# A change to a kernel

A Trainium2 kernel in Tile for eight cores. Each change is traced through the code before it is run; then its result is given, and at the end why.

## The inputs

From the reference program:

~~~python
kernel_name = 'mk_seq_preln_d1_jaxref_r4_1f2186'
~~~

The reference program's inputs, by name, type and shape, before any split over the cores:

~~~text
L0_attn_x: bfloat16 [1, 4096, 512]
L0_attn_A_log: bfloat16 [512, 16]
L0_attn_D: bfloat16 [512]
L0_attn_x_proj_w: bfloat16 [160, 512]
L0_attn_dt_proj_w: bfloat16 [512, 128]
L0_attn_dt_proj_b: bfloat16 [512]
L0_ffn_router_logits: bfloat16 [512, 8]
L0_ffn_gating_einsum: bfloat16 [8, 2, 512, 512]
L0_ffn_linear: bfloat16 [8, 512, 512]
L0_ffn_per_expert_scale: bfloat16 [8]
L0_ffn_router_scale: bfloat16 [512]
~~~

## The kernel

This version passes the check below. Parts that the changes do not touch are left out, as marked.

~~~python
import concourse.tile as tile
import concourse.bass as bass
from concourse import mybir
F32 = mybir.dt.float32
BF = mybir.dt.bfloat16
OP = mybir.AluOpType
AF = mybir.ActivationFunctionType
AX = mybir.AxisListType
ET = mybir.EngineType
G = [list(range(8))]
MESH = ("core_a", "core_b", "hbm")
CH = [128, 128, 128, 128]
NC = len(CH)
SLOT = 64
LIMIT = SLOT
WPRE = 1
WARM = 14
BASE = [8 * sum(CH[:c]) for c in range(NC)]
def input_shard_spec():
    return {
        "L0_attn_A_log": (MESH, None),
        "L0_ffn_gating_einsum": (MESH, None, None, None),
    }
def kernel(tc, ins, outs):
# ... lines 25 to 28 left out
    dld = [nc.dram_tensor(f"dld{c}", [64, 8, n], F32) for c, n in enumerate(CH)]
    bcd = [nc.dram_tensor(f"bcd{c}", [32, 8, n], F32) for c, n in enumerate(CH)]
    rud = [nc.dram_tensor(f"rud{c}", [128, 8, n], BF) for c, n in enumerate(CH)]
    yrd = [nc.dram_tensor(f"yrd{c}", [n, 8, 64], F32) for c, n in enumerate(CH[:-1])]
    ogd = [nc.dram_tensor(f"ogd{c}", [8, n, 512], BF) for c, n in enumerate(CH)]
    with tc.sbuf_pool(name="w", bufs=1) as W, tc.sbuf_pool(name="sc", bufs=2) as A:
        early_cm = tc.sbuf_pool(name="early", bufs=1)
        E = early_cm.__enter__()
        xbs = {}
        wx = E.tile([128, 512], BF, name="wx")
        wbc = E.tile([32, 512], BF, name="wbc")
        wdt = E.tile([128, 4, 128], BF, name="wdt")
        bt = W.tile([128, 2, 64], BF, name="bt")
        gl = E.tile([128, 8, 512], BF, name="gl")
        dbc = W.tile([128, 512], BF, name="dbc")
        alog = E.tile([8, 128], BF, name="alog")
        rw = E.tile([128, 4, 8], BF, name="rw")
        rs = E.tile([4, 128], BF, name="rs")
        pes = W.tile([128, 8], BF, name="pes")
        def ldx(c):
            n = CH[c]
            xbs[c] = E.tile([128, 512], BF, name=f"xb{c}") if c in (0, 2) else A.tile([128, 512], BF, name="xb")
            nc.sync.dma_start(out=xbs[c][0:n], in_=x[0, bass.ds(pid * n + BASE[c], n), :])
# ... lines 52 to 65 left out
        nc.sync.dma_start(out=rs[:], in_=ins["L0_ffn_router_scale"].rearrange("(a p) -> a p", p=128))
        nc.sync.dma_start(out=pes[:], in_=ins["L0_ffn_per_expert_scale"][:].partition_broadcast(128))
        nhalf = W.tile([128, 1], F32, name="nhalf")
        idb = W.tile([128, 128], BF, name="idb")
        idf = W.tile([128, 128], F32, name="idf")
        seld = W.tile([128, 8, 128], BF, name="seld")
        idd = W.tile([128, 2, 128], BF, name="idd")
        sel32 = W.tile([128, 4, 32], F32, name="sel32")
        before = W.tile([128, 128], BF, name="before")
        ones1 = W.tile([128, 1], BF, name="ones1")
        base1 = W.tile([128, 8], F32, name="base1")
        slots = W.tile([128, 512], mybir.dt.float16, name="slots")
        nc.vector.memset(nhalf[:], -0.5)
        kw = dict(allow_small_or_imprecise_dtypes=True)
        it = E.tile([128, 128], F32, name="it")
        it3 = E.tile([128, 8, 8, 16], BF, name="it3")
        it2 = E.tile([128, 2, 2, 64], F32, name="it2")
        it5 = E.tile([128, 4, 32], F32, name="it5")
        t1 = E.tile([128, 1024], BF, name="t1")
        t2 = it
        pre = W.tile([128, 1], F32, name="pre")
        def consts1():
            nc.scalar.activation(pre[:], nhalf[:], AF.Softplus)
            nc.gpsimd.iota(it[:], pattern=[[-1, 128]], base=0, channel_multiplier=1, **kw)
            nc.gpsimd.iota(it3[:], pattern=[[-8, 8], [-1, 8], [0, 16]], base=0, channel_multiplier=1, **kw)
            nc.gpsimd.iota(it2[:], pattern=[[-64, 2], [0, 2], [-1, 64]], base=0, channel_multiplier=1, **kw)
            nc.gpsimd.iota(it5[:], pattern=[[128, 4], [-16, 32]], base=0, channel_multiplier=1, **kw)
            nc.vector.tensor_scalar(idf[:], it[:], 0.0, None, OP.is_equal)
            nc.vector.tensor_copy(idb[:], idf[:])
            nc.vector.tensor_scalar(before[:], it[:], 0.0, None, OP.is_lt)
            nc.vector.memset(ones1[:], 1.0)
            nc.gpsimd.iota(base1[:], pattern=[[SLOT, 8]], base=1, channel_multiplier=0, **kw)
            nc.gpsimd.iota(slots[:], pattern=[[1, 512]], base=1, channel_multiplier=0, **kw)
            i3 = it3[:].rearrange("p a b c -> p (a b c)")
            nc.vector.tensor_scalar(t1[:], i3, 0.0, None, OP.is_equal)
            nc.vector.scalar_tensor_tensor(seld[:].rearrange("p a b -> p (a b)"), i3, 64.0, t1[:], OP.is_equal, OP.add)
        def consts2():
            nc.vector.tensor_scalar(idd[:], it2[:].rearrange("p a b c -> p a (b c)"), 0.0, None, OP.is_equal)
            i5 = it5[:].rearrange("p a b -> p (a b)")
            nc.vector.tensor_scalar(t2[:], i5, 0.0, None, OP.is_ge)
            nc.vector.scalar_tensor_tensor(sel32[:].rearrange("p a b -> p (a b)"), i5, 15.0, t2[:], OP.is_le, OP.mult)
        wxT = W.tile([128, 4, 128], BF, name="wxT")
        wbcT = W.tile([128, 4, 32], BF, name="wbcT")
        wdtT = W.tile([128, 8, 2, 64], BF, name="wdtT")
        asc = W.tile([128, 8], F32, name="asc")
        rwf = W.tile([128, 4, 8], F32, name="rwf")
        wg = W.tile([128, 8, 4, 1024], BF, name="wg")
        hlast = W.tile([128, 8], F32, name="hlast")
        rec0 = E.tile([128, 8, 2 * CH[0]], BF, name="rec0")
        yrl = W.tile([128, 8, 64], F32, name="yrl")
        shared = [d[:] for d in dld + bcd + rud + yrd + ogd] + [wg[:].rearrange("p r a h -> p (r a h)"), rec0[:].rearrange("p a b -> p (a b)"), yrl[:].rearrange("p a b -> p (a b)")]
        cc_cm = tc.collective(replica_groups=G, shared_outs=shared, sems=5 * NC + 4)
        cc = cc_cm.__enter__()
        sems = list(cc.sems)
        def exchange(dst, src, **kw):
            sem = sems.pop()
            inc = cc.remote_dma_broadcast_einops(dst, src, remote_sem=sem, **kw)
            cc.wait_inc(sem, inc, acquire=[dst])
        A2A = dict(rearrange="R P S F -> S P R F")
        AG = dict(repeat="R p f -> S p R f")
        with tc.psum_pool(name="qps", bufs=1) as Q:
            def bank(tag, shape, dt=F32):
                return Q.tile(shape, dt, name=tag, bufs=2 if tag == "gp" else 1)
            xds, recus, BCs = {}, {}, {}
            def prologue(c):
                n = CH[c]
                def ps(shape, dt=F32):
                    return bank("acc", shape, dt)
                yield R("DVE", .8, [("xd", 0)])
                st = A.tile([128, 6], F32, name="st")
                mv = A.tile([128, 2], F32, name="mv")
                rstd = A.tile([128, 1], F32, name="rstd")
                xc = xbs[c][0:n]
                nc.vector.bn_stats(st[0:n], xc)
                nc.vector.bn_aggr(mv[0:n], st[0:n])
                nc.vector.tensor_scalar(rstd[0:n], mv[0:n, 1:2], 1e-5, None, OP.add)
                yield R("Pool", .5)
                nc.gpsimd.tensor_tensor(rstd[0:n], rstd[0:n], nhalf[0:n], OP.pow)
                yield R("DVE", .5)
                u = A.tile([128, 512], F32, name="u", bufs=1)
                uh = A.tile([128, 512], BF, name="uh", bufs=1)
                ul = A.tile([128, 512], BF, name="ul", bufs=1)
                nc.vector.tensor_scalar(u[0:n], xc, mv[0:n, 0:1], rstd[0:n], OP.subtract, OP.mult)
                yield R("ACT", .52)
                nc.scalar.copy(uh[0:n], u[0:n])
                uT = A.tile([128, 4, 2, n], BF, name="uT", bufs=1)
                def tr(k, src):
                    tp = ps([128, 4, n], BF)
                    for a in range(4):
                        nc.tensor.transpose(tp[:, a, :], src[0:n, a * 128:(a + 1) * 128], idb[0:n, 0:n])
                    return tp
                yield R("PE", .3, acq=["acc"])
# ... lines 158 to 160 left out
                rel("acc")
                yield R("Pool", 1.1)
                nc.gpsimd.tensor_sub(ul[0:n], u[0:n], uh[0:n])
                yield R("PE", .3, acq=["acc"])
                tp = tr(1, ul)
# ... lines 166 to 168 left out
                def proj(dst, w):
                    for k in range(2):
                        for a in range(4):
                            nc.tensor.matmul(dst[:], w[:, a, :], uT[:, a, k, :], start=(a + k == 0), stop=(a + k == 4))
# ... lines 173 to 176 left out
                drh = A.tile([128, n], BF, name="drh", bufs=1)
                drl = A.tile([128, n], BF, name="drl", bufs=1)
                nc.scalar.copy(drh[:], ps_r[:])
                yield R("DVE", .2)
                nc.vector.tensor_sub(drl[:], ps_r[:], drh[:])
                rel("acc")
# ... lines 183 to 186 left out
                paybc = A.tile([32, n], F32, name="paybc", bufs=1)
# ... lines 188 to 191 left out
                sp = A.tile([128, 8, n], F32, name="sp", bufs=1)
                payu = A.tile([128, 8, n], BF, name="payu", bufs=1)
# ... lines 194 to 228 left out
                xd = A.tile([128, 512], F32, name="xd", bufs=3)
# ... lines 230 to 232 left out
            def pro01(c, extra):
# ... lines 234 to 236 left out
                st = A.tile([128, 6], F32, name="st")
                mv = A.tile([128, 2], F32, name="mv")
                rstd = A.tile([128, 1], F32, name="rstd")
# ... lines 240 to 246 left out
                u = A.tile([128, 512], F32, name=("u", "u2", "u2T")[c], bufs=1)
                uh = A.tile([128, 512], BF, name="ob" if c == 1 else "uh", bufs=1)
                ul = A.tile([128, 512], BF, name="u2b" if c == 1 else "ul", bufs=2 if c == 1 else 1)
# ... lines 250 to 253 left out
                uT = A.tile([128, 4, 2, n], BF, name="yt" if c == 1 else "uT", bufs=1)
                def tr(tag, src):
                    tp = bank(tag, [128, 4, n], BF)
                    for a in range(4):
                        nc.tensor.transpose(tp[:, a, :], src[0:n, a * 128:(a + 1) * 128], idb[0:n, 0:n])
                    return tp
# ... lines 260 to 268 left out
                def proj(dst, w):
                    for k in range(2):
                        for a in range(4):
                            nc.tensor.matmul(dst[:], w[:, a, :], uT[:, a, k, :], start=(a + k == 0), stop=(a + k == 4))
# ... lines 273 to 275 left out
                drh = A.tile([128, n], BF, name="drh", bufs=1) if c != 1 else A.tile([128, n], BF, name="ge")
                drl = A.tile([128, n], BF, name="drl", bufs=1) if c != 1 else A.tile([128, n], BF, name="ub")
                nc.scalar.copy(drh[:], ps_r[:])
                def pum(pu, hf):
                    for i in range(4):
                        s = 4 * hf + i
                        for k in range(2):
                            nc.tensor.matmul(pu[:, i, :], idd[:, s % 2, :], uT[:, s // 2, k, :], start=(k == 0), stop=(k == 1))
                def dt(tag, hf):
                    p = bank(tag, [128, 4, n])
                    for i in range(4):
                        s = 4 * hf + i
                        nc.tensor.matmul(p[:, i, :], bt[:].rearrange("p a b -> p (a b)"), idb[:, s:s + 1].broadcast_to([128, n]), start=True, stop=False)
                        lw = wdtT[:, s].rearrange("p a b -> p (a b)")
                        nc.tensor.matmul(p[:, i, :], lw, drh[:], start=False, stop=False)
                        nc.tensor.matmul(p[:, i, :], lw, drl[:], start=False, stop=True)
                    return p
# ... lines 293 to 295 left out
                else:
                    pu2 = Q.tile([128, 8, n], F32, name="du")
# ... lines 298 to 304 left out
                sp = A.tile([128, 8, n], F32, name="sp", bufs=1) if c != 1 else A.tile([128, 8, n], F32, name="Y", bufs=3)
                du = A.tile([128, 8, n], F32, name="Y", bufs=3)
                pay = A.tile([128, 8, 2, n], BF, name="X", bufs=5)
# ... lines 308 to 328 left out
                paybc = A.tile([32, n], F32, name="paybc", bufs=1) if c != 1 else A.tile([32, n], F32, name="ac")
# ... lines 330 to 343 left out
                xd = A.tile([128, 512], F32, name="xd", bufs=3)
# ... lines 345 to 348 left out
            def ldbc(c):
                T = 8 * CH[c]
                r = []
                if c:
                    recus[c] = A.tile([128, 8, CH[c]], BF, name="recu")
                    nc.sync.dma_start(out=recus[c][:], in_=rud[c][:])
                for k in range(2):
                    t = A.tile([128, T], F32, name="Bq" if k == 0 else "Cq")
                    nc.sync.dma_start(out=t[:], in_=bcd[c][16 * k:16 * k + 16].rearrange("p r t -> p (r t)").unsqueeze(0).broadcast_to([8, 16, T]))
                    r.append(t)
                BCs[c] = r
            sm = {}
            def wprep1():
                tq = Q.tile([128, 2048], BF, name="du")
                sm[0] = tq
                for a in range(4):
                    nc.tensor.transpose(tq[:, a * 128:(a + 1) * 128], wx[:, a * 128:(a + 1) * 128], idb[:])
                for a in range(4):
                    nc.tensor.transpose(tq[:, 512 + a * 128:512 + (a + 1) * 128], wdt[:, a, :], idb[:])
                for a in range(4):
                    nc.tensor.transpose(tq[:, 1024 + a * 32:1024 + (a + 1) * 32], wbc[:, a * 128:(a + 1) * 128], idb[0:32, 0:32])
                nc.tensor.transpose(tq[:, 1152:1160], alog[:], idb[0:8, 0:8])
            rsT = E.tile([128, 4], F32, name="rsT")
            alT = E.tile([128, 8], F32, name="alT")
            def wprep2():
                tq = sm[0]
                nc.scalar.copy(wxT[:].rearrange("p a b -> p (a b)"), tq[:, 0:512])
                for k in range(2):
                    nc.vector.tensor_copy(wdtT[:, :, k, :], tq[:, 512:1024].rearrange("p (s d) -> p s d", s=8))
                nc.vector.tensor_copy(wbcT[:].rearrange("p a b -> p (a b)"), tq[:, 1024:1152])
                nc.vector.tensor_copy(alT[:], tq[:, 1152:1160])
            def wprep3():
                tr_ = bank("tk", [128, 4], BF)
                nc.tensor.transpose(tr_[:], rs[:], idb[0:4, 0:4])
                nc.vector.tensor_scalar(rsT[:], tr_[:], float(512.0 ** -0.5), None, OP.mult)
                nc.scalar.activation(asc[:], alT[:], AF.Exp)
                nc.vector.tensor_scalar(asc[:], asc[:], -1.0, None, OP.mult)
                for a in range(4):
                    nc.vector.tensor_scalar(rwf[:, a, :], rw[:, a, :], rsT[:, a:a + 1], None, OP.mult)
            wgT = E.tile([128, 4, 1024], BF, name="wgT")
            def wgate(a, tag):
                tpu = bank(tag, [128, 1024], BF)
                for m in range(8):
                    nc.tensor.transpose(tpu[:, m * 128:(m + 1) * 128], gl[:, m, a * 128:(a + 1) * 128], idb[:])
                return tpu
            def wsend(a):
                exchange(wg[:, :, a, :], wgT[:, a, :], **AG)
            def wjob():
                for a in range(WPRE, 4):
                    yield R("PE", .6, acq=["up"])
                    tpu = wgate(a, "up")
                    yield R("ACT", .95)
                    nc.scalar.copy(wgT[:, a, :], tpu[:])
                    rel("up")
                    yield R("Pool", .4, key=("wsend", a), dma=5.9, extra=2.5)
                    wsend(a)
            steps = [(c, j) for c in range(NC) for j in range(8)]
            X, Y, DU, DL, yps = {}, {}, {}, {}, {}
            def ld(s):
                if s >= len(steps):
                    return
                c, j = steps[s]
                T = 8 * CH[c]
                X[s] = A.tile([128, T], F32, name="X", bufs=5)
                if c == 0:
                    return
                nc.sync.dma_start(out=X[s][:], in_=dld[c][8 * j:8 * j + 8].rearrange("p r t -> p (r t)").unsqueeze(1).broadcast_to([8, 16, T]))
            def duB(s):
                if s >= len(steps):
# ... lines 418 to 420 left out
                DU[s] = Q.tile([128, 8 * n], F32, name="du")
# ... lines 422 to 432 left out
            def ex(s):
                if s >= len(steps):
                    return
                c, j = steps[s]
                n = CH[c]
                if c == 0:
                    for g in range(2):
                        nc.scalar.activation(X[s][:, g * 4 * n:(g + 1) * 4 * n], DL[s][g][:], AF.Exp, scale=asc[:, j:j + 1])
                    return
                nc.scalar.activation(X[s][:], X[s][:], AF.Exp, scale=asc[:, j:j + 1])
            def db(s):
                if s >= len(steps):
                    return
                c, j = steps[s]
                Y[s] = A.tile([128, 8 * CH[c]], F32, name="Y", bufs=3)
                nc.vector.tensor_mul(Y[s][:], DU[s][:], BCs[c][0][:])
            def sc(s):
                c, j = steps[s]
                T = 8 * CH[c]
                nc.vector.tensor_tensor_scan(Y[s][:], X[s][:], Y[s][:], 0.0 if c == 0 else hlast[:, j:j + 1], OP.mult, OP.add)
            def hl(s):
                if s < 0:
                    return
                c, j = steps[s]
                T = 8 * CH[c]
                if c < NC - 1:
                    nc.scalar.copy(hlast[:, j:j + 1], Y[s][:, T - 1:T])
            def pm(s):
                c, j = steps[s]
                nc.gpsimd.tensor_mul(X[s][:], Y[s][:], BCs[c][1][:])
            def ns(s):
                if s < 0:
                    return
                c, j = steps[s]
                n = CH[c]
                if j == 0:
                    yps[c] = Q.tile([128, 2, 2 * n], F32, name="y")
                for g in range(4):
                    nc.tensor.matmul(yps[c][32 * g:32 * g + 32, j // 4, :], sel32[:, j % 4, :], X[s][:, g * 2 * n:(g + 1) * 2 * n],
                                     start=(j % 4 == 0), stop=(j % 4 == 3), tile_position=(0, 32 * g), skip_group_check=True)
            M = {}
            def post(c):
                n = CH[c]
                yield R("ACT", .5, [("ns", 8 * c + 7), ("post", c - 1), ("xd", 1), ("xd", 2)])
                ysb = A.tile([128, 2, 2 * n], F32, name="u2T", bufs=1)
                nc.scalar.copy(ysb[:], yps[c][:])
# ... lines 479 to 485 left out
                yt = A.tile([128, 8, 64], F32, name="yt", bufs=1)
# ... lines 487 to 489 left out
                rel("tk")
                yield R("Pool", .4, extra=2.5, dma=.8)
                if c < NC - 1:
                    yr = A.tile([128, 8, 64], F32, name="yr", bufs=1)
                    exchange(yrd[c][:], yt[0:n], **A2A)
                    yield R("SP", .1, extra=2.2, dma=.8)
                    nc.sync.dma_start(out=yr[0:n], in_=yrd[c][:])
                else:
                    yr = yrl
                    exchange(yr[0:n], yt[0:n], **A2A)
                yield R("DVE", 1.6, [("ob", c - 2), ("xd", c)], key=("x1", c))
                x1 = A.tile([128, 512], F32, name="x1")
                st = A.tile([128, 6], F32, name="st")
                mv = A.tile([128, 2], F32, name="mv")
                rstd = A.tile([128, 1], F32, name="rstd")
                r2 = A.tile([128, 1], F32, name="r2")
                nc.vector.tensor_add(x1[0:n], yr[0:n].rearrange("p a b -> p (a b)"), xds[c][0:n])
                nc.vector.bn_stats(st[0:n], x1[0:n])
                nc.vector.bn_aggr(mv[0:n], st[0:n])
                nc.vector.tensor_scalar(rstd[0:n], mv[0:n, 1:2], 1e-5, None, OP.add)
                yield R("Pool", .9, key=("rstd", c))
                nb = A.tile([128, 1], F32, name="nb")
                nc.gpsimd.tensor_tensor(rstd[0:n], rstd[0:n], nhalf[0:n], OP.pow)
                nc.gpsimd.tensor_tensor(nb[0:n], mv[0:n, 0:1], rstd[0:n], OP.mult)
                nc.gpsimd.tensor_scalar(nb[0:n], nb[0:n], -1.0, None, OP.mult)
                yield R("ACT", .52, key=("u2", c))
                u2 = A.tile([128, 512], F32, name="u2", bufs=1)
                nc.scalar.activation(u2[0:n], x1[0:n], AF.Identity, bias=nb[0:n], scale=rstd[0:n])
                yield R("PE", .9, acq=["tk"])
                tps = bank("tk", [128, 4, n])
                for a in range(4):
                    nc.tensor.transpose(tps[:, a, :], u2[0:n, a * 128:(a + 1) * 128], idf[0:n, 0:n])
                yield R("ACT", .5, key=("u2T", c))
                u2T = A.tile([128, 4, n], F32, name="u2T", bufs=1)
                nc.scalar.copy(u2T[:], tps[:])
                rel("tk")
                yield R("Pool", 1.1, [("rstd", c)], chain=False)
                nc.gpsimd.tensor_tensor(r2[0:n], mv[0:n, 1:2], rstd[0:n], OP.mult)
                nc.gpsimd.tensor_tensor(r2[0:n], r2[0:n], rstd[0:n], OP.mult)
                nc.gpsimd.tensor_scalar(r2[0:n], r2[0:n], 1e-6, None, OP.add)
                nc.gpsimd.tensor_tensor(r2[0:n], r2[0:n], nhalf[0:n], OP.pow)
                yield R("PE", 1.7, [("u2T", c)], acq=["tk"], chain=False, key=("lps", c))
                lps = bank("tk", [128, 8])
                for a in range(4):
                    nc.tensor.matmul(lps[0:n], u2T[:, a, :], rwf[:, a, :], start=(a == 0), stop=(a == 3))
                yield R("ACT", .5, [("u2", c), ("fb", c - 2)], chain=False)
                u2b = A.tile([128, 512], BF, name="u2b")
                nc.scalar.copy(u2b[0:n], u2[0:n])
                yield R("DVE", 1.0, [("lps", c)], chain=False, key=("msk", c))
                lg = A.tile([128, 16], F32, name="lg", bufs=1)
                mx = A.tile([128, 8], F32, name="mx", bufs=1)
                nm = A.tile([128, 1], F32, name="nm", bufs=1)
                rep = A.tile([128, 16], F32, name="rep", bufs=1)
                exx = A.tile([128, 8], F32, name="exx", bufs=1)
                msk = A.tile([128, 8], BF, name="msk")
                wt = A.tile([128, 8], F32, name="wt")
                sm = A.tile([128, 1], F32, name="sm")
                sl = A.tile([128, 8], F32, name="sl", bufs=1)
                top = A.tile([128, 8], F32, name="top", bufs=1)
                w12 = A.tile([128, 2], F32, name="w12")
                flag = A.tile([1, 2], mybir.dt.int32, name="flag")
                nc.vector.memset(lg[0:n, 8:16], -3e38)
                nc.vector.tensor_scalar(lg[0:n, 0:8], lps[0:n], r2[0:n], None, OP.mult)
                rel("tk")
                nc.vector.max(mx[0:n], lg[0:n, 0:8])
                nc.vector.tensor_scalar(nm[0:n], mx[0:n, 0:1], -1.0, None, OP.mult)
                nc.vector.memset(mx[0:n, 2:8], -3e38)
                nc.vector.match_replace(rep[0:n], mx[0:n], lg[0:n], 3e38)
                nc.vector.tensor_tensor(msk[0:n], rep[0:n, 0:8], lg[0:n, 0:8], OP.not_equal)
                yield R("PE", .15, acq=["tk"], key=("pos", c))
                pp = bank("tk", [128, 16])
                nc.tensor.matmul(pp[0:n, 0:8], before[0:n, 0:n], msk[0:n], start=True, stop=True)
                nc.tensor.matmul(pp[0:1, 8:16], ones1[0:n], msk[0:n], start=True, stop=True, skip_group_check=True)
                yield R("ACT", .2, [("msk", c)], tab="exp", chain=False)
                nc.scalar.activation(exx[0:n], lg[0:n, 0:8], AF.Exp, bias=nm[0:n])
                yield R("DVE", 2.2, [("pos", c)])
                nc.vector.tensor_tensor(sl[0:n], pp[0:n, 0:8], base1[0:n], OP.add)
                nc.vector.reduce_max(w12[0:1, 0:1], pp[0:1, 8:16], axis=AX.X)
                rel("tk")
                nc.vector.tensor_tensor(sl[0:n], sl[0:n], msk[0:n], OP.mult)
                nc.vector.tensor_scalar(flag[:, 0:1], w12[0:1, 0:1], float(LIMIT), None, OP.is_gt)
                nc.vector.max(top[0:n], sl[0:n])
                nc.vector.tensor_mul(wt[0:n], msk[0:n], exx[0:n])
                nc.vector.reduce_sum(sm[0:n], wt[0:n], axis=AX.X)
                nc.vector.reciprocal(sm[0:n], sm[0:n])
                nc.vector.scalar_tensor_tensor(wt[0:n], wt[0:n], sm[0:n], pes[0:n], OP.mult, OP.mult)
                for k in range(2):
                    nc.vector.scalar_tensor_tensor(rep[0:n, 8 * k:8 * k + 8], sl[0:n], top[0:n, k:k + 1], wt[0:n], OP.is_equal, OP.mult)
                nc.vector.reduce_sum(w12[0:n], rep[0:n].rearrange("p (k e) -> p k e", k=2), axis=AX.X)
                yield R("DVE", 1.1, [("gat", 4 * c - 1)])
                sel = A.tile([128, 512], BF, name="sel", bufs=1)
                selw = A.tile([128, 512], BF, name="u2", bufs=1)
                nc.vector.tensor_scalar(sel[0:n], slots[0:n], top[0:n, 0:1], w12[0:n, 0:1], OP.is_equal, OP.mult)
                nc.vector.tensor_scalar(selw[0:n], slots[0:n], top[0:n, 1:2], w12[0:n, 1:2], OP.is_equal, OP.mult)
                nc.vector.tensor_add(selw[0:n], selw[0:n], sel[0:n])
                nc.vector.tensor_scalar(sel[0:n], selw[0:n], 0.0, None, OP.not_equal)
                M[c] = dict(x1=x1, u2b=u2b, wt=wt, sel=sel, flag=flag)
                for p in range(4):
                    add(pair(c, p), 0)
                yield R("PE", .3, [("scat", 4 * c - 1)], acq=["tk"])
                stp = bank("tk", [128, 4, 128], BF)
                for p in range(4):
                    nc.tensor.transpose(stp[:, p, 0:n], selw[0:n, 128 * p:128 * p + 128], idb[0:n, 0:n])
                yield R("ACT", .48, key=("post", c))
                swT = A.tile([128, 4, 128], BF, name="swT", bufs=1)
                nc.scalar.copy(swT[:, :, 0:n], stp[:, :, 0:n])
                rel("tk")
                M[c]["swT"] = swT
            def mm_half(dst, src, e, o, t0, t1):
                for h in range(4):
                    for a in range(4):
                        nc.tensor.matmul(dst[:, h, t0:t1], wg[:, e, a, o + h * 128:o + h * 128 + 128], src[:, a, t0:t1], start=(a == 0), stop=(a == 3))
            def pair(c, p):
                k = 4 * c + p
                m = M[c]
                n = CH[c]
                yield R("PE", .27, [("gat", k - 1), ("up", k - 2)] + ([("fb", c - 1)] if p == 0 else []), acq=["tk"], key=("gat", k))
                xp = bank("tk", [128, 4, 128])
                for a in range(4):
                    nc.tensor.matmul(xp[:, a, :], m["u2b"][0:n, a * 128:a * 128 + 128], m["sel"][0:n, 128 * p:128 * p + 128], start=True, stop=True)
                yield R("ACT", .48, key=("xg", k))
                xg = A.tile([128, 4, 128], BF, name="xg")
# ... lines 612 to 615 left out
                for e in range(2):
                    mm_half(gp, xg, 2 * p + e, 0, SLOT * e, SLOT * e + SLOT)
                yield R("PE", 1.08, [("up", k - 1)], acq=["up"], key=("up", k))
                up = bank("up", [128, 4, 128])
                for e in range(2):
                    mm_half(up, xg, 2 * p + e, 512, SLOT * e, SLOT * e + SLOT)
                yield R("ACT", .48, [("gate", k), ("mul", k - 2), ("ge", k - 1)], key=("ge", k), tab="gelu", chain=False)
                ge = A.tile([128, 4, 128], BF, name="ge")
                nc.scalar.activation(ge[:], gp[:], AF.Gelu_apprx_tanh)
# ... lines 625 to 628 left out
                else:
                    yield R("ACT", .48, [("up", k), ("mul", k - 2)], chain=False)
                    ub = A.tile([128, 4, 128], BF, name="ub")
                    nc.scalar.copy(ub[:], up[:])
                    rel("up")
                yield R("DVE", .6 if tail else .35, [("up", k), ("ge", k), ("dn", k - 2), ("mul", k - 1)], key=("mul", k))
                ac = A.tile([128, 4, 128], BF, name="ac")
                nc.vector.tensor_mul(ac[:], ub[:], ge[:])
                if tail:
                    rel("up")
                yield R("PE", 1.06, [("dn", k - 1), ("lin", 2 * p + 1)], acq=["gp"], key=("dn", k))
                yp = bank("gp", [128, 512])
                for h in range(4):
                    for e in range(2):
                        nc.tensor.matmul(yp[SLOT * e:SLOT * e + SLOT, :], ac[:, h, SLOT * e:SLOT * e + SLOT], L_[0][:, 2 * p + e, h, :],
                                         start=(h == 0), stop=(h == 3), tile_position=(0, SLOT * e), skip_group_check=True)
                yield R("DVE" if tail else "ACT", .6 if tail else .48, [("scat", k - 1)])
                yb = A.tile([128, 512], BF, name="yb", bufs=1)
                (nc.vector.tensor_copy if tail else nc.scalar.copy)(yb[:], yp[:])
                rel("gp")
                yield R("PE", .27, [("scat", k - 1), ("post", c), ("pacc", 1)], acq=["acc"] if p == 0 else [], key=("scat", k))
                if p == 0:
                    m["acc"] = Q.tile([128, 512], F32, name="acc")
                acc = m["acc"]
                nc.tensor.matmul(acc[0:n], m["swT"][:, p, 0:n], yb[:], start=(p == 0), stop=(p == 3), skip_group_check=True)
                if p == 3:
                    yield R("PE", .7, acq=["gp", "gp", "up"], key=("fb", c))
                    every_token(c)
                    for k_ in ("gp", "gp", "up"):
                        rel(k_)
                    for k_ in ("ACT", "DVE"):
                        eng_free[k_] += .7
                    yield R("DVE", .6, [("fin", c - 1)], key=("ob", c))
                    ob = A.tile([128, 512], BF, name="ob", bufs=1)
                    nc.vector.tensor_add(ob[0:n], acc[0:n], m["x1"][0:n])
                    rel("acc")
                    yield R("Pool", .4, key=("fin", c), extra=2.5, dma=3.0)
                    exchange(ogd[c][:], ob[0:n], repeat="R p f -> S R p f")
                    yield R("SP", .1)
                    nc.sync.dma_start(out=out[0, BASE[c]:BASE[c] + 8 * n, :].flatten().rearrange("(p f) -> p f", p=128), in_=ogd[c][:].rearrange("r p f -> (r p f)").rearrange("(p f) -> p f", p=128))
            def every_token(c):
                m = M[c]
                n = CH[c]
                acc, x1 = m["acc"], m["x1"]
                v = nc.values_load(m["flag"][0:1, 0:1], engines=[ET.PE, ET.Activation, ET.DVE], min_val=0, max_val=1)
                with tc.If(v > 0):
                    tp = bank("up", [128, 4, n], BF)
                    for a in range(4):
                        nc.tensor.transpose(tp[:, a, :], m["u2b"][0:n, a * 128:a * 128 + 128], idb[0:n, 0:n])
                    uf = A.tile([128, 4, n], BF, name="xg")
                    nc.scalar.copy(uf[:], tp[:])
                    nc.vector.memset(acc[0:n], 0.0)
                    for e in range(8):
                        gp = bank("gp", [128, 512])
                        up = bank("up", [128, 512])
                        for o, dst in ((0, gp), (512, up)):
                            for a in range(4):
                                w = wg[:, e, a, o:o + 512]
                                nc.tensor.matmul(dst[0:n], uf[:, a, :], w, start=(a == 0), stop=(a == 3))
                        ge = A.tile([128, 512], BF, name="ge")
                        nc.scalar.activation(ge[0:n], gp[0:n], AF.Gelu_apprx_tanh)
                        ac = A.tile([128, 512], BF, name="ac")
                        nc.vector.tensor_mul(ac[0:n], up[0:n], ge[0:n])
                        tp = bank("gp", [128, 4, n], BF)
                        for a in range(4):
                            nc.tensor.transpose(tp[:, a, :], ac[0:n, a * 128:a * 128 + 128], idb[0:n, 0:n])
                        aT = A.tile([128, 4, n], BF, name="ub")
                        nc.scalar.copy(aT[:], tp[:])
                        yp = bank("up", [128, 512])
                        for h in range(4):
                            w = L_[0][:, e, h, :]
                            nc.tensor.matmul(yp[0:n], aT[:, h, :], w, start=(h == 0), stop=(h == 3))
                        nc.vector.scalar_tensor_tensor(x1[0:n], yp[0:n], m["wt"][0:n, e:e + 1], x1[0:n], OP.mult, OP.add)
            NS = len(steps)
            L_ = [None]
            ev, jobs = {}, []
            eng_free = dict.fromkeys(("PE", "ACT", "DVE", "Pool", "SP", "DMA"), 0.0)
            res = {k: [0.0] * v for k, v in dict(tk=1, gp=2, up=1, y=1, acc=1).items()}
            now, table = [0.0], ["exp"]
            LAT = 0.15
            def R(eng, dur, deps=(), acq=(), tab=None, extra=0.0, key=None, chain=True, dma=0.0):
                return dict(eng=eng, dur=dur, deps=[d for d in deps if d[1] >= 0], acq=list(acq), tab=tab, extra=extra, key=key, chain=chain, dma=dma)
            def rel(k):
                res[k].append(now[0])
            def add(gen, prio):
                j = dict(gen=gen, prio=prio, t=now[0])
                j["req"] = next(gen, None)
                if j["req"] is not None:
                    jobs.append(j)
            def start(j):
                q = j["req"]
                t = j["t"] + LAT if q["chain"] else 0.0
                for d in q["deps"]:
                    if d not in ev:
                        return None
                    t = max(t, ev[d] + LAT)
                for k in set(q["acq"]):
                    m = q["acq"].count(k)
                    if len(res[k]) < m:
                        return None
                    t = max(t, sorted(res[k])[m - 1] + LAT)
                pen = 1.28 if q["tab"] and q["tab"] != table[0] else 0.0
                return max(t, eng_free[q["eng"]]) + pen, t - j["prio"] + pen
            def run():
                while jobs:
# ... lines 734 to 739 left out
                    for k in q["acq"]:
                        res[k].remove(min(res[k]))
                    if q["tab"]:
                        table[0] = q["tab"]
                    print("OPS %.2f %.2f %s %s %s" % (t, q["dur"], q["eng"], j["prio"], q["key"]), j["gen"].__name__, j["t"])
                    eng_free[q["eng"]] = t + q["dur"]
                    fin = t + q["dur"]
                    if q["dma"]:
                        fin = eng_free["DMA"] = max(fin, eng_free["DMA"]) + q["dma"]
                    now[0] = j["t"] = fin + q["extra"]
                    if q["key"]:
# ... lines 751 to 754 left out
            def s_ld():
                for s in range(3, NS):
                    yield R("SP", .1, [("ns", s - 5), ("sent", s // 8)], key=("ld", s), extra=2.2 if s > 7 else 0.0, dma=1.6 if s > 7 else 0.0, chain=False)
                    ld(s)
            def s_bc():
                for c in range(1, NC):
                    yield R("SP", .3, [("sent", c), ("pm", 8 * c - 9), ("duB", 8 * c - 9), ("ld", 8 * c - 3)], key=("bc", c), extra=2.2, dma=4.0, chain=False)
                    ldbc(c)
            def s_du():
                for s in range(NS):
                    c = s // 8
                    yield R("PE", .6 if c else 1.4, [("db", s - 1), ("bc", c)], acq=[] if c else ["gp", "gp"], key=("duB", s), chain=False)
                    duB(s)
            def s_ex():
                for s in range(NS):
                    yield R("ACT", 1.05 if s > 7 else 1.15, [("ld", s) if s > 7 else ("duB", s)], tab="exp", key=("ex", s), chain=False)
                    ex(s)
                    if s < 8:
                        rel("gp")
                        rel("gp")
            def s_scan():
                for s in range(NS):
                    yield R("DVE", 1.15, [("duB", s), ("pm", s - 3), ("hl", s - 3)], key=("db", s), chain=False)
                    db(s)
                    yield R("DVE", 2.24, [("ex", s), ("hl", s - 8)], key=("sc", s))
                    sc(s)
            def s_hl():
                for s in range(NS):
                    yield R("ACT", .1, [("sc", s)], key=("hl", s), chain=False)
                    hl(s)
            def s_pm():
                for s in range(NS):
                    yield R("Pool", 2.3, [("sc", s), ("hl", s)], key=("pm", s), chain=False)
                    pm(s)
            def s_ns():
                for s in range(NS):
                    yield R("PE", .65, [("pm", s)], acq=["y"] if s % 8 == 0 else [], key=("ns", s), chain=False)
                    ns(s)
                    if s % 8 == 7:
                        add(post(s // 8), 8)
            def s_xd(c):
                yield R("Pool", 1.1, [("pm", 2 * c)])
                next(ps3[c])
                yield R("Pool", 1.1, key=("xd", c))
                next(ps3[c], None)
            def s_lin():
                yield R("SP", .05, [("duB", 7), ("xd", 0), ("xd", 2), ("wsend", 3), ("ld", 14)])
                early_cm.__exit__(None, None, None)
                cm = tc.sbuf_pool(name="lin", bufs=1, reuse_waits="tile")
                lin = cm.__enter__().tile([128, 8, 4, 512], BF, name="lin")
                L_[:] = [lin, cm]
                for e in range(8):
                    yield R("SP", .1, [("ld", 14 + e // 2)], key=("lin", e), extra=2.0, dma=1.6)
                    nc.sync.dma_start(out=lin[:, e], in_=ins["L0_ffn_linear"][e].rearrange("(a p) f -> p a f", p=128))
            man = tc.manual_schedule(engines={ET.PE, ET.Activation, ET.DVE, ET.Pool, ET.SP})
            man.__enter__()
            wu = A.tile([128, 512], BF, name="ac")
# ... lines 812 to 814 left out
            def warm(k):
                for _ in range(k):
                    nc.tensor.matmul(wps[:], wu[:, 0:128], wu[:], start=True, stop=True)
            def nothing():
                pass
# ... lines 820 to 823 left out
            def hop(c, m=1):
                for _ in range(m):
                    next(ps3[c])
                    hops[c] += 1
# ... lines 828 to 878 left out
~~~

## The check

Each version is built for the chip and then run in the instruction-level simulator with its race detector on. The run must end, and the outputs must be finite and agree with the reference within bounds. A version can fail by a data race, a semaphore race, a deadlock, NaN or inf, wrong values, a read of memory that it has not written, or a refusal by the build. The simulator fills memory that was never written with NaN and refuses most reads of bytes that still belong to an earlier tile. Tile gives a tile its slot at its first write; tiles of one tag take their slots in the order in which the code first writes them, while other ready work may be reordered; a deadlock over slots is found when the kernel is built.

## Change 1, to the kernel above

~~~diff
--- before.py
+++ after.py
@@ -73,9 +73,10 @@
         sel32 = W.tile([128, 4, 32], F32, name="sel32")
         before = W.tile([128, 128], BF, name="before")
         ones1 = W.tile([128, 1], BF, name="ones1")
-        base1 = W.tile([128, 8], F32, name="base1")
-        slots = W.tile([128, 512], mybir.dt.float16, name="slots")
+        slots = W.tile([128, 64], BF, name="slots")
+        nlim = W.tile([128, 1], F32, name="nlim")
         nc.vector.memset(nhalf[:], -0.5)
+        nc.vector.memset(nlim[:], -float(LIMIT))
         kw = dict(allow_small_or_imprecise_dtypes=True)
         it = E.tile([128, 128], F32, name="it")
         it3 = E.tile([128, 8, 8, 16], BF, name="it3")
@@ -92,10 +93,9 @@
             nc.gpsimd.iota(it5[:], pattern=[[128, 4], [-16, 32]], base=0, channel_multiplier=1, **kw)
             nc.vector.tensor_scalar(idf[:], it[:], 0.0, None, OP.is_equal)
             nc.vector.tensor_copy(idb[:], idf[:])
-            nc.vector.tensor_scalar(before[:], it[:], 0.0, None, OP.is_lt)
+            nc.vector.tensor_scalar(before[:], it[:], 0.0, None, OP.is_le)
             nc.vector.memset(ones1[:], 1.0)
-            nc.gpsimd.iota(base1[:], pattern=[[SLOT, 8]], base=1, channel_multiplier=0, **kw)
-            nc.gpsimd.iota(slots[:], pattern=[[1, 512]], base=1, channel_multiplier=0, **kw)
+            nc.gpsimd.iota(slots[:], pattern=[[1, SLOT]], base=1, channel_multiplier=0, **kw)
             i3 = it3[:].rearrange("p a b c -> p (a b c)")
             nc.vector.tensor_scalar(t1[:], i3, 0.0, None, OP.is_equal)
             nc.vector.scalar_tensor_tensor(seld[:].rearrange("p a b -> p (a b)"), i3, 64.0, t1[:], OP.is_equal, OP.add)
@@ -497,23 +497,42 @@
                 else:
                     yr = yrl
                     exchange(yr[0:n], yt[0:n], **A2A)
-                yield R("DVE", 1.6, [("ob", c - 2), ("xd", c)], key=("x1", c))
+                last = c == NC - 1
                 x1 = A.tile([128, 512], F32, name="x1")
                 st = A.tile([128, 6], F32, name="st")
                 mv = A.tile([128, 2], F32, name="mv")
                 rstd = A.tile([128, 1], F32, name="rstd")
+                nb = A.tile([128, 1], F32, name="nb")
                 r2 = A.tile([128, 1], F32, name="r2")
-                nc.vector.tensor_add(x1[0:n], yr[0:n].rearrange("p a b -> p (a b)"), xds[c][0:n])
-                nc.vector.bn_stats(st[0:n], x1[0:n])
-                nc.vector.bn_aggr(mv[0:n], st[0:n])
-                nc.vector.tensor_scalar(rstd[0:n], mv[0:n, 1:2], 1e-5, None, OP.add)
-                yield R("Pool", .9, key=("rstd", c))
-                nb = A.tile([128, 1], F32, name="nb")
-                nc.gpsimd.tensor_tensor(rstd[0:n], rstd[0:n], nhalf[0:n], OP.pow)
+                u2 = A.tile([128, 512], F32, name="u2", bufs=1)
+                var = mv[0:n, 1:2]
+                yv = yr[0:n].rearrange("p a b -> p (a b)")
+                if last:
+                    yield R("DVE", 1.6, [("ob", c - 2), ("xd", c)], key=("x1", c))
+                    nc.vector.tensor_add(x1[0:n], yv, xds[c][0:n])
+                    nc.vector.bn_stats(st[0:n], x1[0:n])
+                    nc.vector.bn_aggr(mv[0:n], st[0:n])
+                    nc.vector.tensor_scalar(rstd[0:n], var, 1e-5, None, OP.add)
+                    yield R("Pool", .6, key=("rstd", c))
+                    nc.gpsimd.tensor_tensor(rstd[0:n], rstd[0:n], nhalf[0:n], OP.pow)
+                else:
+                    yield R("Pool", 1.1, [("ob", c - 2), ("xd", c)], key=("x1", c))
+                    nc.gpsimd.tensor_tensor(x1[0:n], yv, xds[c][0:n], OP.add)
+                    yield R("ACT", .6)
+                    nc.scalar.activation(u2[0:n], x1[0:n], AF.Identity, accum_out=st[0:n, 0:1])
+                    yield R("Pool", .2)
+                    nc.gpsimd.tensor_scalar(mv[0:n, 0:1], st[0:n, 0:1], -1.0 / 512, None, OP.mult)
+                    yield R("ACT", .6)
+                    nc.scalar.activation(u2[0:n], x1[0:n], AF.Square, bias=mv[0:n, 0:1], accum_out=st[0:n, 1:2])
+                    yield R("Pool", .7, key=("rstd", c))
+                    nc.gpsimd.tensor_scalar(var, st[0:n, 1:2], 1.0 / 512, None, OP.mult)
+                    nc.gpsimd.tensor_scalar(rstd[0:n], var, 1e-5, None, OP.add)
+                    nc.gpsimd.tensor_tensor(rstd[0:n], rstd[0:n], nhalf[0:n], OP.pow)
+                yield R("Pool", .3)
                 nc.gpsimd.tensor_tensor(nb[0:n], mv[0:n, 0:1], rstd[0:n], OP.mult)
-                nc.gpsimd.tensor_scalar(nb[0:n], nb[0:n], -1.0, None, OP.mult)
+                if last:
+                    nc.gpsimd.tensor_scalar(nb[0:n], nb[0:n], -1.0, None, OP.mult)
                 yield R("ACT", .52, key=("u2", c))
-                u2 = A.tile([128, 512], F32, name="u2", bufs=1)
                 nc.scalar.activation(u2[0:n], x1[0:n], AF.Identity, bias=nb[0:n], scale=rstd[0:n])
                 yield R("PE", .9, acq=["tk"])
                 tps = bank("tk", [128, 4, n])
@@ -535,18 +554,18 @@
                 yield R("ACT", .5, [("u2", c), ("fb", c - 2)], chain=False)
                 u2b = A.tile([128, 512], BF, name="u2b")
                 nc.scalar.copy(u2b[0:n], u2[0:n])
-                yield R("DVE", 1.0, [("lps", c)], chain=False, key=("msk", c))
+                yield R("DVE", .95, [("lps", c)], chain=False, key=("msk", c))
                 lg = A.tile([128, 16], F32, name="lg", bufs=1)
                 mx = A.tile([128, 8], F32, name="mx", bufs=1)
                 nm = A.tile([128, 1], F32, name="nm", bufs=1)
                 rep = A.tile([128, 16], F32, name="rep", bufs=1)
                 exx = A.tile([128, 8], F32, name="exx", bufs=1)
+                ex2 = A.tile([128, 2], F32, name="ex2", bufs=1)
                 msk = A.tile([128, 8], BF, name="msk")
-                wt = A.tile([128, 8], F32, name="wt")
+                wt = A.tile([128, 8], BF, name="wt")
                 sm = A.tile([128, 1], F32, name="sm")
-                sl = A.tile([128, 8], F32, name="sl", bufs=1)
-                top = A.tile([128, 8], F32, name="top", bufs=1)
-                w12 = A.tile([128, 2], F32, name="w12")
+                sl = A.tile([128, 8], BF, name="sl", bufs=1)
+                over = A.tile([1, 9], F32, name="over", bufs=1)
                 flag = A.tile([1, 2], mybir.dt.int32, name="flag")
                 nc.vector.memset(lg[0:n, 8:16], -3e38)
                 nc.vector.tensor_scalar(lg[0:n, 0:8], lps[0:n], r2[0:n], None, OP.mult)
@@ -560,41 +579,46 @@
                 pp = bank("tk", [128, 16])
                 nc.tensor.matmul(pp[0:n, 0:8], before[0:n, 0:n], msk[0:n], start=True, stop=True)
                 nc.tensor.matmul(pp[0:1, 8:16], ones1[0:n], msk[0:n], start=True, stop=True, skip_group_check=True)
-                yield R("ACT", .2, [("msk", c)], tab="exp", chain=False)
+                yield R("ACT", .4, [("msk", c)], tab="exp", chain=False)
+                nc.scalar.activation(ex2[0:n], mx[0:n, 0:2], AF.Exp, bias=nm[0:n], accum_out=sm[0:n])
                 nc.scalar.activation(exx[0:n], lg[0:n, 0:8], AF.Exp, bias=nm[0:n])
-                yield R("DVE", 2.2, [("pos", c)])
-                nc.vector.tensor_tensor(sl[0:n], pp[0:n, 0:8], base1[0:n], OP.add)
-                nc.vector.reduce_max(w12[0:1, 0:1], pp[0:1, 8:16], axis=AX.X)
+                if last:
+                    yield R("DVE", .35, key=("wt", c))
+                    nc.vector.reciprocal(sm[0:n], sm[0:n])
+                    nc.vector.scalar_tensor_tensor(wt[0:n], exx[0:n], sm[0:n], pes[0:n], OP.mult, OP.mult)
+                else:
+                    yield R("Pool", .5, key=("wt", c))
+                    nc.gpsimd.tensor_scalar(exx[0:n], exx[0:n], sm[0:n], None, OP.divide)
+                    nc.gpsimd.tensor_tensor(wt[0:n], exx[0:n], pes[0:n], OP.mult)
+                yield R("DVE", .75, [("pos", c), ("gat", 4 * c - 1)], chain=False, key=("sel", c))
+                sel = A.tile([128, 8, SLOT], BF, name="sel", bufs=1)
+                selw = A.tile([128, 8, SLOT], BF, name="u2", bufs=1)
+                nc.vector.tensor_tensor(sl[0:n], pp[0:n, 0:8], msk[0:n], OP.mult)
+                nc.vector.tensor_tensor(sel[0:n], slots[0:n].unsqueeze(1).broadcast_to([n, 8, SLOT]), sl[0:n].unsqueeze(2).broadcast_to([n, 8, SLOT]), OP.is_equal)
+                yield R("ACT", .2, [("pos", c)], chain=False)
+                nc.scalar.activation(over[0:1, 0:8], pp[0:1, 8:16], AF.Relu, bias=nlim[0:1], accum_out=over[0:1, 8:9])
                 rel("tk")
-                nc.vector.tensor_tensor(sl[0:n], sl[0:n], msk[0:n], OP.mult)
-                nc.vector.tensor_scalar(flag[:, 0:1], w12[0:1, 0:1], float(LIMIT), None, OP.is_gt)
-                nc.vector.max(top[0:n], sl[0:n])
-                nc.vector.tensor_mul(wt[0:n], msk[0:n], exx[0:n])
-                nc.vector.reduce_sum(sm[0:n], wt[0:n], axis=AX.X)
-                nc.vector.reciprocal(sm[0:n], sm[0:n])
-                nc.vector.scalar_tensor_tensor(wt[0:n], wt[0:n], sm[0:n], pes[0:n], OP.mult, OP.mult)
-                for k in range(2):
-                    nc.vector.scalar_tensor_tensor(rep[0:n, 8 * k:8 * k + 8], sl[0:n], top[0:n, k:k + 1], wt[0:n], OP.is_equal, OP.mult)
-                nc.vector.reduce_sum(w12[0:n], rep[0:n].rearrange("p (k e) -> p k e", k=2), axis=AX.X)
-                yield R("DVE", 1.1, [("gat", 4 * c - 1)])
-                sel = A.tile([128, 512], BF, name="sel", bufs=1)
-                selw = A.tile([128, 512], BF, name="u2", bufs=1)
-                nc.vector.tensor_scalar(sel[0:n], slots[0:n], top[0:n, 0:1], w12[0:n, 0:1], OP.is_equal, OP.mult)
-                nc.vector.tensor_scalar(selw[0:n], slots[0:n], top[0:n, 1:2], w12[0:n, 1:2], OP.is_equal, OP.mult)
-                nc.vector.tensor_add(selw[0:n], selw[0:n], sel[0:n])
-                nc.vector.tensor_scalar(sel[0:n], selw[0:n], 0.0, None, OP.not_equal)
-                M[c] = dict(x1=x1, u2b=u2b, wt=wt, sel=sel, flag=flag)
+                M[c] = dict(x1=x1, u2b=u2b, wt=wt, msk=msk, sel=sel[:].rearrange("p e j -> p (e j)"), flag=flag)
                 for p in range(4):
                     add(pair(c, p), 0)
+                wv = wt[0:n].unsqueeze(2).broadcast_to([n, 8, SLOT])
+                if last:
+                    yield R("DVE", .6, [("wt", c), ("sel", c)], chain=False)
+                    nc.vector.tensor_tensor(selw[0:n], sel[0:n], wv, OP.mult)
+                else:
+                    yield R("Pool", 1.1, [("wt", c), ("sel", c)], chain=False)
+                    nc.gpsimd.tensor_tensor(selw[0:n], sel[0:n], wv, OP.mult)
                 yield R("PE", .3, [("scat", 4 * c - 1)], acq=["tk"])
                 stp = bank("tk", [128, 4, 128], BF)
                 for p in range(4):
-                    nc.tensor.transpose(stp[:, p, 0:n], selw[0:n, 128 * p:128 * p + 128], idb[0:n, 0:n])
+                    nc.tensor.transpose(stp[:, p, 0:n], selw[0:n, 2 * p:2 * p + 2].rearrange("p e j -> p (e j)"), idb[0:n, 0:n])
                 yield R("ACT", .48, key=("post", c))
                 swT = A.tile([128, 4, 128], BF, name="swT", bufs=1)
                 nc.scalar.copy(swT[:, :, 0:n], stp[:, :, 0:n])
                 rel("tk")
                 M[c]["swT"] = swT
+                yield R("Pool", .2)
+                nc.gpsimd.tensor_scalar(flag[:, 0:1], over[0:1, 8:9], 0.0, None, OP.is_gt)
             def mm_half(dst, src, e, o, t0, t1):
                 for h in range(4):
                     for a in range(4):
@@ -678,6 +702,8 @@
                     uf = A.tile([128, 4, n], BF, name="xg")
                     nc.scalar.copy(uf[:], tp[:])
                     nc.vector.memset(acc[0:n], 0.0)
+                    wm = A.tile([128, 8], F32, name="exx", bufs=1)
+                    nc.vector.tensor_tensor(wm[0:n], m["wt"][0:n], m["msk"][0:n], OP.mult)
                     for e in range(8):
                         gp = bank("gp", [128, 512])
                         up = bank("up", [128, 512])
@@ -698,7 +724,7 @@
                         for h in range(4):
                             w = L_[0][:, e, h, :]
                             nc.tensor.matmul(yp[0:n], aT[:, h, :], w, start=(h == 0), stop=(h == 3))
-                        nc.vector.scalar_tensor_tensor(x1[0:n], yp[0:n], m["wt"][0:n, e:e + 1], x1[0:n], OP.mult, OP.add)
+                        nc.vector.scalar_tensor_tensor(x1[0:n], yp[0:n], wm[0:n, e:e + 1], x1[0:n], OP.mult, OP.add)
             NS = len(steps)
             L_ = [None]
             ev, jobs = {}, []
~~~

### Trace

1. Hunks in order.
 - Constants: `base1` goes; `slots` becomes bf16 [128, 64]; `nlim` [128, 1] F32 is added and filled with -64.
 - `consts1`: `before` uses `is_le`; one iota goes; the `slots` iota has 64 values.
 - `post`, router tiles: `ex2` and `over` are new; `wt` and `sl` become bf16; `top` and `w12` go.
 - `post`, routing: `sm` comes from an accumulator; `sel`/`selw` are [128, 8, 64]; `flag` is written by Pool at the very end.
 - `every_token`: `wm`, under tag `exx`, replaces `m["wt"]` in the final multiply-add.

2. Slot numbers. `it[p, i] = p - i`, so `before` with `is_le` is 1 where p <= i. The matmul `before.T @ msk` gives an inclusive count, 1 for the first token of an expert. `slots` runs 1..64. `sl = pp * msk` is 0 for an unselected expert and 1..128 otherwise; bf16 holds those integers exactly. A third token of expert 5 gets sl = 3 and hits column 5*64 + 2. The old form gave exclusive count 2 plus base 5*64 + 1 = 323, which is the same column, 322. A token past 64 matches nothing, and that case is flagged. The numbers agree.

3. The flag condition. `over[0:1, 0:8] = Relu(count - 64)` with bias `nlim[0:1]`, summed into `over[0:1, 8:9]`; `is_gt 0.0` holds exactly where some count exceeds 64. `nc.vector.memset(nlim[:], -float(LIMIT))` supplies the bias bytes. The old test was max > 64. Equivalent.

4. Is `flag` written before `every_token(c)` loads it? The write now follows the step with `key=("post", c)`, and `pair` waits only on that key: `("scat", k - 1), ("post", c)`. No event names the flag. For p = 0 the first scatter waits for `post`; fb comes after p = 3's scatter. Each later scatter needs its own `yb` (.48 on ACT, or .6 on DVE in the tail), which waits for the preceding scatter, so three more rounds of at least about .48 + .27 plus latencies lie between. `res` allows two `gp`, and `yb` is what releases the one `dn` took, so gate/dn work of later pairs is held back as well. The flag step carries priority 8, needs .15 latency and .2 of Pool, and at worst sits behind one `pm` of 2.3. It comes first by a few microseconds. The choice rule of `run` is left out, so this rests on modelled times and not on an event.

5. Statistics for c < 3. `accum_out=st[0:n, 0:1]` holds the row sum; `mv[:,0] = -sum/512`; Square with that bias accumulates sum((x - mean)^2); `var = /512`, as `bn_aggr` gives. `nb = mv0 * rstd` is already -mean*rstd, and the negation is guarded by `if last`. `r2` reads `mv[0:n, 1:2]`, written in both branches. The Trainium skill's page on ScalarE activation tables states that the accumulator output adds fp32 results along the free dimension. Both outputs are F32. Square is a filler function with a 1 ULP budget. Values hold.

6. `u2` early. Tag `u2`, bufs=1: scratch writes now precede the real one, all on ACT into one tile. The prior occupant is `selw` of c - 1, read by the `stp` transposes before key `("post", c-1)`, which the first step of `post(c)` requires. For c = 0 the occupant is `pro01`'s c = 1 tile, and `("xd", 1)` guards it. Within `post(c)`, `u2`'s readers (the transposes and the `u2b` copy) are yielded before `selw` takes the slot. No cycle here.

7. Pool operands. `x1`, `yr`, `xds`, `st`, `mv`, `exx`, `sm`, `pes`, `sel`, `wt`, `over` and `flag` are all SBUF tiles. The PSUM page of the Trainium skill bars GpSimd from PSUM; `lps` and `pp` are read only by DVE and ACT. Legal on memory. `OP.divide` with a [P, 1] scalar stands beside `OP.pow`, which Pool already runs; the Trainium skill does not list Pool's ALU ops.

8. `pp` now has two reading engines: DVE for `sl`, ACT for `over`, in one bank. The same page says read against read on one bank and quadrant collides. Does anything order them? Tile's bank tracking serializes any same-bank pair of two engines within one tensor, and `pp` is one tile. `rel("tk")` follows the later read. Closed.

9. Weights. `mx[0:n, 0:2]` holds the top two logits and `sm` is the sum of their exponentials after subtracting the max, so it is at least 1. `wt = exx / sm * pes` is finite for all eight experts, nonzero for unselected ones too. `selw = sel * wt` zeroes those. The old `selw` was bf16 too, so rounding there is unchanged in kind. Writer before reader: keys `("wt", c)` and `("sel", c)` are both yielded earlier in the same generator.

10. Layout. `sel` as [128, 8, 64] flattens to 512 columns; pair p takes 128p..128p+127, experts 2p and 2p+1. `selw[0:n, 2*p:2*p+2]` flattens to 128 contiguous columns: p = 0 gives columns 0..127, p = 3 gives 384..511. Both match `SLOT * e` in `pair`. The two broadcast operands of `is_equal` have step 0 in a free dimension only, and partitions start at 0.

11. Lifetimes. `msk` and `wt` have the pool's two buffers and are now read at fb(c). Their writes in `post(c+2)` follow the `u2b` step, which requires `("fb", c)`. `flag(c+2)` is later still. `over`, bufs=1, is read by the flag step long before `post(c+1)` reaches its Relu. `x1` keeps `("ob", c - 2)`.

12. `wm` under tag `exx`, bufs=1. Can fb(c) fall between the ACT write of `exx(c+1)` and its read for `wt`? Then `wm` would claim a slot with a reader still to come. That window is one chained step, perhaps 1 to 2.5 microseconds if `pm` delays Pool. The pairs of chunk c begin after its `sel`, while `post(c+1)` has at least one exchange-length wait and the norm before its `exx`. A hit is possible in principle but needs a narrow coincidence; outside it, whichever tile is written later waits on readers already issued.

13. Removed names: printed lines use `base1`, `top` and `w12` only in deleted text. The removed waits are replaced: `("gat", 4 * c - 1)` moves to the new `sel` step, and `("pos", c)` guards both `pp` readers. Event keys `x1`, `rstd`, `msk` and `pos` still exist in both branches, so no printed dependency loses its producer.

14. Weighing. No certain fault follows from the traced lines. Two timing-dependent places remain: the flag write after key `post` (step 4), whose riskiest access is the load in `every_token`, covered by the scatter chain `[("scat", k - 1), ("post", c), ("pacc", 1)]`; and the `exx` slot (step 12), a narrow window. Arithmetic, layout and operand legality hold, so the forecast is a pass, with residual risk mostly in slot order or a builder refusal.

Verdict before the run: it passes the check (chance of passing: 75 in 100).

### Result

The version was refused by the build.

~~~text
AssertionError: tensor_scalar on nc.gpsimd: op0=divide and op1=bypass must each be one of bypass, add, subtract, mult, max, min, is_equal, is_gt, is_ge, is_le, is_lt, the Pool engine's TENSOR_SCALAR op set (neuron-cc: NCC_IXCG966 "Instruction engine check failed (Pool)"; a bit-vector op pair is a Vector-engine-only form there, NCC_IBIR766). not_equal and the bit-vector ops run on nc.vector.tensor_scalar; divide, pow, mod and abs_max on neither engine's tensor_scalar
~~~

## Trying a fix

The build refuses a Pool `tensor_scalar` whose `op0` is `divide` and whose `op1` is `bypass`. Only one printed line has that form: `nc.gpsimd.tensor_scalar(exx[0:n], exx[0:n], sm[0:n], None, OP.divide)`, which the change added for chunks 0 to 2. The existing `OP.pow` calls are no precedent, because they are `tensor_tensor` calls. The message allows `divide` and `pow` on neither engine's `tensor_scalar`, so moving the line to DVE would not help. The other printed Pool `tensor_scalar` calls use `mult`, `add` or `is_gt`, all in the set. A repair must supply `exx / sm`. `sm` is at least 1, so raising it to -0.5 with `nhalf` and squaring gives its reciprocal, and `mult` applies it. This keeps the weights on Pool, as the change intends, and needs no new tile.

~~~diff
--- before.py
+++ after.py
@@ -589,5 +589,7 @@
                 else:
                     yield R("Pool", .5, key=("wt", c))
-                    nc.gpsimd.tensor_scalar(exx[0:n], exx[0:n], sm[0:n], None, OP.divide)
+                    nc.gpsimd.tensor_tensor(sm[0:n], sm[0:n], nhalf[0:n], OP.pow)
+                    nc.gpsimd.tensor_tensor(sm[0:n], sm[0:n], sm[0:n], OP.mult)
+                    nc.gpsimd.tensor_scalar(exx[0:n], exx[0:n], sm[0:n], None, OP.mult)
                     nc.gpsimd.tensor_tensor(wt[0:n], exx[0:n], pes[0:n], OP.mult)
                 yield R("DVE", .75, [("pos", c), ("gat", 4 * c - 1)], chain=False, key=("sel", c))
~~~

The kernel already builds Pool `tensor_tensor` with `pow` and with `mult` on one column, and `mult` is in the named set for `tensor_scalar`. The two added instructions use existing tiles, with no more space and no new tag; their rounding is far below that of the bf16 `wt`. The step's modelled .5 is unchanged, so the emission order stays. What remains is a second fault hidden by the refusal: the late `flag` write, or `wm` taking the `exx` slot at a bad moment. Chance of passing: 74 in 100.

The patched version passed the check.

The run confirms that the refused op was the only bar to this check; the patched version was not run on a chip. The patch cures the fault: the quotient is still formed on Pool. It gives up a single divide for three instructions and rounds differently. Calling `nc.vector.reciprocal(sm[0:n], sm[0:n])` first, as the `last` branch does, was another place to mend, with one DVE instruction. The passing run does not prove that every choice of modelled times in `run` leaves the late `flag` write or the `exx` slot safe.

## Why change 1 failed

The rule comes from the message: the builder checks an op against the set of the exact instruction on the exact engine, when `post` issues it for the first chunk, before any value, slot or order matters. Before the change these lines were safe because the weights were normalised on DVE, by `nc.vector.reciprocal(sm[0:n], sm[0:n])` and a multiply, with no division op at all.

On a chip. The build refuses this version, so no program exists and nothing reaches a chip.

The trace in hindsight. Step 7 went wrong. It met the operation and closed it with "`OP.divide` with a [P, 1] scalar stands beside `OP.pow`, which Pool already runs". That carried acceptance from one instruction to another. In the passing kernel the printed Pool `tensor_scalar` calls use only `OP.mult` and `OP.add`, and no printed line of it divides on any engine. The changed version's own DVE branch uses `reciprocal`. The form itself was the clue; the message gives the op list.

Step 14's "operand legality hold" falls with it. Step 12 left a slot coincidence on `exx` open, and step 4 rested the flag order on modelled times; the patched version keeps both, and the check passed. The arithmetic of step 2 recounts correctly.

To carry over. When a change moves arithmetic to another engine or instruction, check each op against the set of that exact instruction on that engine: pow in Pool's `tensor_tensor` says nothing about divide or pow in its `tensor_scalar`.
